# Transformer decoder layer with LoRA attention, RoPE and butterfly feed-forward network

A Trainium2 kernel in Tile, and a series of changes to it. Each change is traced through the code, then its result is given.

The kernel runs a software pipeline over steps `s`. In a steady step TensorE computes scores for `largest` (row maxima) and, 24 steps behind, for `weights`, where ScalarE takes `AF.Exp`; `weigh` then multiplies by V and columns of ones, and `turn_back` divides by the sum. Most projections, RoPE, output projection, layer norms and the feed-forward network are placed through `others` and `holes`, while the butterfly stages are folded into `wup` and `wdn` by a list of tasks whose `begin` parts are issued up to two tasks ahead. Weights, Q, K and V live mostly in `const` tiles, other activations in SBUF pools, and matmul results in PSUM pools that ScalarE or VectorE empties. Semaphores are derived from the traced order of reads and writes on each tile, and each listed engine keeps its traced order.

## The inputs

The reference program's inputs, by name, type and shape:

~~~text
L0_attn_query: float32 [16, 512, 256]
L0_attn_wq: float32 [256, 256]
L0_attn_wk: float32 [256, 256]
L0_attn_wv: float32 [256, 256]
L0_attn_wo: float32 [256, 256]
L0_attn_Aq: float32 [256, 8]
L0_attn_Bq: float32 [8, 256]
L0_attn_Av: float32 [256, 8]
L0_attn_Bv: float32 [8, 256]
L0_ffn_W_exp: float32 [256, 1024]
L0_ffn_b_exp: float32 [1024]
L0_ffn_up_weights: float32 [10, 512, 2, 2]
L0_ffn_up_bias: float32 [1024]
L0_ffn_down_weights: float32 [10, 512, 2, 2]
L0_ffn_W_con: float32 [1024, 256]
L0_ffn_b_con: float32 [256]
L0_ffn_down_bias: float32 [256]
~~~

## The kernel

This version passes the check below.

~~~python
from collections import deque
from contextlib import ExitStack
import numpy as np
import concourse.bass as bass
import concourse.tile as tile
from concourse import mybir
from concourse.masks import make_identity
from concourse._compat import with_exitstack
F32 = mybir.dt.float32
BF16 = mybir.dt.bfloat16
AF = mybir.ActivationFunctionType
ALU = mybir.AluOpType
PSUM = bass.MemoryType.PSUM
P = 128
NH = 16
DH = 16
HG = 32
NG = P // HG
NS = 10
NSP = 7
LN_EPS = 1e-5
MASKED = -float(2**30)
HUGE = 3.0e38
LORA_SCALE = 32.0 / 8.0
QK_SCALE = 1.0 / DH**0.5
BEHIND = 3
@with_exitstack
def decoder_layer(
    ctx: ExitStack,
    tc: tile.TileContext,
    x: bass.AP,
    xT: bass.AP,
    wq: bass.AP,
    wk: bass.AP,
    wv: bass.AP,
    wo: bass.AP,
    lora_in: bass.AP,
    wexpT: bass.AP,
    coef_up: bass.AP,
    coef_dn: bass.AP,
    up_bias: bass.AP,
    wcon: bass.AP,
    b_con: bass.AP,
    down_bias: bass.AP,
    rope: bass.AP,
    stages: bass.AP,
    out: bass.AP,
):
    nc = tc.nc
    B, T, D = x.shape
    NT = T // P
    NC = D // P
    DHID = wcon.shape[0]
    NHC = DHID // P
    DA = D + 1
    NQ = NC * 2
    const = ctx.enter_context(tc.tile_pool(name="const", bufs=1))
    small = ctx.enter_context(tc.tile_pool(name="small", bufs=2))
    ring2 = ctx.enter_context(tc.tile_pool(name="ring2", bufs=2))
    zpool = ctx.enter_context(tc.tile_pool(name="z", bufs=3))
    ppool = ctx.enter_context(tc.tile_pool(name="probs", bufs=3))
    hpool = ctx.enter_context(tc.tile_pool(name="hid", bufs=1))
    ps_w = ctx.enter_context(tc.tile_pool(name="ps_w", bufs=3, space=PSUM))
    ps_a = ctx.enter_context(tc.tile_pool(name="ps_a", bufs=1, space=PSUM))
    ps_b = ctx.enter_context(tc.tile_pool(name="ps_b", bufs=1, space=PSUM))
    ps_pv = ctx.enter_context(tc.tile_pool(name="ps_pv", bufs=1, space=PSUM))
    def bank(name, shape):
        return ps_w.tile(shape, F32, tag="w", name=name)
    wqk = const.tile([P, NC, 2 * D], F32, name="wqk")
    wv_sb = const.tile([P, NC, D], F32, name="wv_sb")
    wo_sb = const.tile([P, NC, D], F32, name="wo_sb")
    rope_sb = const.tile([P, 2, T], F32, name="rope_sb")
    lora = const.tile([8, 4, D], F32, name="lora")
    nc.scalar.dma_start(wqk[:, :, 0:D], wq.rearrange("(c p) e -> p c e", p=P))
    nc.sync.dma_start(lora, lora_in)
    xTs, zs = {}, {}
    def load_xT(b):
        xTs[b] = ring2.tile([P, NC, T], F32, tag="xT", name=f"xT_{b}")
        nc.sync.dma_start(xTs[b], xT[b].rearrange("(c p) t -> p c t", p=P))
    def load_x(b):
        zs[b] = zpool.tile([P, NT, D], F32, tag="z", name=f"z_{b}")
        nc.sync.dma_start(zs[b], x[b].rearrange("(t p) d -> p t d", p=P))
    load_xT(0)
    nc.scalar.dma_start(wqk[:, :, D : 2 * D], wk.rearrange("(c p) e -> p c e", p=P))
    nc.scalar.dma_start(wv_sb, wv.rearrange("(c p) e -> p c e", p=P))
    nc.sync.dma_start(rope_sb, rope)
    early = hpool.tile([P, NHC * T], F32, tag="h", name="early")
    ya = early[:, 0 : NHC * DA].rearrange("p (c d) -> p c d", d=DA)
    stage_bufs = {}
    def load_stages(pair):
        for i in range(2):
            side, c = divmod(2 * pair + i, NHC)
            if pair % 2 == 0:
                buf = small.tile([P, NSP, P], F32, tag="stg", name=f"stg_{side}_{c}")
            else:
                at = NHC * DA + i * NSP * P
                buf = early[:, at : at + NSP * P].rearrange("p (n q) -> p n q", q=P)
            nc.sync.dma_start(buf, stages[:, side, c])
            stage_bufs[side, c] = buf
    load_stages(0)
    nc.scalar.dma_start(ya, wexpT.rearrange("(c p) d -> p c d", p=P))
    load_stages(1)
    coefs = const.tile([P, 2, NS - NSP, NHC, 2], F32, name="coefs")
    ubias = const.tile([P, NHC], F32, name="ubias")
    wdn = const.tile([P, NHC, D], F32, name="wdn")
    bias2 = const.tile([P, 2, D], F32, name="bias2")
    def load_rest():
        nc.sync.dma_start(coefs[:, 0], coef_up)
        nc.sync.dma_start(coefs[:, 1], coef_dn)
        nc.sync.dma_start(ubias, up_bias)
        nc.sync.dma_start(wdn, wcon.rearrange("(c p) d -> p c d", p=P))
        nc.sync.dma_start(wo_sb, wo.rearrange("(c p) e -> p c e", p=P))
        nc.sync.dma_start(bias2[:, 0, :], b_con.partition_broadcast(P))
        nc.sync.dma_start(bias2[:, 1, :], down_bias.partition_broadcast(P))
    yb = const.tile([P, NHC, DA], F32, name="yb")
    wup = yb.rearrange("p c d -> p (c d)")[:, 0 : NC * DHID].rearrange(
        "p (c e) -> p c e", c=NC
    )
    hbias = const.tile([P, NHC], F32, name="hbias")
    causal = const.tile([P, T], F32, name="causal")
    nc.vector.memset(causal, 0.0)
    nc.gpsimd.affine_select(
        out=causal[:, T - P : T],
        in_=causal[:, T - P : T],
        pattern=[[-1, P]],
        compare_op=ALU.is_ge,
        fill=MASKED,
        base=0,
        channel_multiplier=1,
    )
    junk = const.tile([P, T], BF16, name="junk")
    ones_row = const.tile([NG, T], F32, name="ones_row")
    nc.vector.memset(ones_row, 1.0)
    zero_row = const.tile([NG, T], F32, name="zero_row")
    nc.vector.memset(zero_row, 0.0)
    ident = const.tile([P, P], F32, name="ident")
    make_identity(nc, ident)
    power = const.tile([P, NT], F32, name="power")
    nc.gpsimd.memset(power, -0.5)
    for n, w_sb in ((0, wqk), (2, wv_sb)):
        for c in range(NC):
            pl = bank(f"pl_{n}_{c}", [P, D])
            nc.tensor.matmul(
                pl, lora[:, n, c * P : (c + 1) * P], lora[:, n + 1, :], start=True, stop=True
            )
            nc.vector.scalar_tensor_tensor(
                w_sb[:, c, 0:D], pl, LORA_SCALE, w_sb[:, c, 0:D], ALU.mult, ALU.add
            )
    NR = 3
    qz, kz, vaugs, mxs = [], [], [], []
    for r in range(NR):
        qz.append([const.tile([P, 2, T], F32, name=f"qz{r}_{c}") for c in range(NC)])
        kz.append([const.tile([P, 2, T], F32, name=f"kz{r}_{c}") for c in range(NC)])
    for r in range(2):
        vaugs.append(const.tile([P, NT, NH, HG], F32, name=f"vaug{r}"))
    for c in range(NC):
        mxs.append(const.tile([P, NT, P], F32, name=f"mx{c}"))
    def slots(ap, first, count):
        return ap.rearrange("(g i) t -> g i t", i=HG)[:, first : first + count, :]
    def prepare_kz(r, engine):
        for c in range(NC):
            engine.memset(kz[r][c][:, 1, :], 0.0)
            nc.sync.dma_start(
                slots(kz[r][c][:, 1, :], 0, 1), ones_row.rearrange("g (o t) -> g o t", o=1)
            )
    def prepare_mx(c):
        nc.gpsimd.memset(mxs[c], 0.0)
    def prepare_vaug(r):
        nc.gpsimd.memset(vaugs[r][:, :, :, DH:HG], 1.0)
    prepare_kz(0, nc.gpsimd)
    def within_chunk(side, c, y, dst, cols):
        parts = {}
        def begin():
            parts["s"] = stage_bufs[side, c]
            parts["t"] = parts["s"][:, 0, :]
        def multiply(n):
            pb = bank(f"pb_{side}_{c}_{n}", [P, P])
            nc.tensor.matmul(pb, parts["s"][:, n, :], parts["t"], start=True, stop=True)
            t = small.tile([P, P], F32, tag="prod", name=f"prod_{side}_{c}_{n}", bufs=4)
            nc.scalar.copy(t, pb)
            parts["t"] = t
        def apply():
            pb = bank(f"pa_{side}_{c}", [P, cols])
            nc.tensor.matmul(pb, parts["t"], y[:, c, :], start=True, stop=True)
            nc.scalar.copy(dst[:, c, :], pb)
        def idle():
            pass
        yield begin, lambda: multiply(1)
        for n in range(2, NSP):
            yield idle, lambda n=n: multiply(n)
        yield idle, apply
    def in_turn(*tasks):
        return [t for several in zip(*tasks) for t in several]
    def across_chunks(side, s, c, src, dst, cols):
        other = c ^ (1 << (s - NSP))
        parts = {}
        def begin():
            t = small.tile([P, cols], F32, tag="cross", name=f"cross_{side}_{s}_{c}", bufs=3)
            nc.gpsimd.tensor_scalar(
                t, src[:, other, :], coefs[:, side, s - NSP, c, 1:2], None, ALU.mult
            )
            parts["t"] = t
        def rest():
            nc.vector.scalar_tensor_tensor(
                dst[:, c, :], src[:, c, :], coefs[:, side, s - NSP, c, 0:1], parts["t"],
                ALU.mult, ALU.add,
            )
        return begin, rest
    def up_done(d, half):
        pt = bank(f"ptw_{d}_{half}", [P, 4, P])
        for n in range(4):
            nc.tensor.transpose(pt[:, n, :], ya[:, 4 * half + n, d * P : (d + 1) * P], ident)
        nc.vector.tensor_copy(
            wup[:, d, half * 4 * P : (half + 1) * 4 * P],
            pt.rearrange("p n q -> p (n q)"),
        )
    def fold_tasks():
        yd = ya[:, :, 0:D]
        def idle():
            pass
        for c in range(0, NHC, 2):
            yield from in_turn(*(within_chunk(0, i, ya, yb, DA) for i in (c, c + 1)))
            yield idle, lambda c=c: load_stages(c // 2 + 2)
        for s in range(NSP, NS):
            src, dst = (yb, ya) if (s - NSP) % 2 == 0 else (ya, yb)
            for c in range(NHC):
                yield across_chunks(0, s, c, src, dst, DA)
        yield idle, lambda: nc.vector.tensor_add(
            hbias, ya[:, :, D : D + 1].rearrange("p c o -> p (c o)"), ubias
        )
        for d in range(NC):
            for half in range(2):
                yield idle, lambda d=d, half=half: up_done(d, half)
        for n, s in enumerate(range(NS - 1, NSP - 1, -1)):
            src, dst = (wdn, yd) if n % 2 == 0 else (yd, wdn)
            for c in range(NHC):
                yield across_chunks(1, s, c, src, dst, D)
        for c in range(0, NHC, 2):
            yield from in_turn(*(within_chunk(1, i, yd, wdn, D) for i in (c, c + 1)))
            if c < 4:
                yield idle, lambda c=c: load_stages(c // 2 + 6)
        yield idle, lambda: nc.vector.tensor_add(
            bias2[:, 0, :], bias2[:, 0, :], bias2[:, 1, :]
        )
    def project(b, side, c):
        pq = bank(f"pqk_{b}_{side}_{c}", [P, T])
        e = side * D + c * P
        for d in range(NC):
            nc.tensor.matmul(
                pq, wqk[:, d, e : e + P], xTs[b][:, d, :], start=(d == 0), stop=(d == NC - 1)
            )
        own = (qz, kz)[side][b % NR][c][:, 0, :]
        if side == 0:
            nc.vector.tensor_scalar(own, pq, QK_SCALE, None, ALU.mult)
        elif b == 0:
            nc.scalar.copy(own, pq)
        else:
            nc.vector.tensor_copy(own, pq)
        swap = ring2.tile([P, T], F32, tag="swap", name=f"swap_{b}_{side}_{c}", bufs=4)
        for e in range(2):
            nc.sync.dma_start(
                swap.rearrange("(i two) t -> i two t", two=2)[:, e, :],
                own.rearrange("(i two) t -> i two t", two=2)[:, 1 - e, :],
            )
        return swap
    def turn(b, side, c, step):
        swap = state["pr", b, side, c]
        z = (qz, kz)[side][b % NR][c]
        engine = nc.vector if b == 0 and side == 0 else nc.gpsimd
        if step == 0:
            engine.tensor_tensor(z[:, 0, :], z[:, 0, :], rope_sb[:, 0, :], ALU.mult)
            return
        if step == 1:
            engine.tensor_tensor(swap, swap, rope_sb[:, 1, :], ALU.mult)
            return
        engine.tensor_tensor(z[:, 0, :], z[:, 0, :], swap, ALU.add)
        if side == 0:
            nc.sync.dma_start(z[:, 1, :], z[:, 0, :])
            nc.sync.dma_start(
                slots(z[:, 1, :], 0, 1), zero_row.rearrange("g (o t) -> g o t", o=1)
            )
        else:
            for g in range(NG):
                odd = slice(HG * g + DH, HG * (g + 1))
                nc.sync.dma_start(z[odd, 1, :], z[odd, 0, :])
            nc.sync.dma_start(
                slots(z[:, 0, :], DH, 1), ones_row.rearrange("g (o t) -> g o t", o=1)
            )
    def project_v(b, t):
        pv = bank(f"pvv_{b}_{t}", [P, D])
        for d in range(NC):
            nc.tensor.matmul(
                pv,
                xTs[b][:, d, t * P : (t + 1) * P],
                wv_sb[:, d, :],
                start=(d == 0),
                stop=(d == NC - 1),
            )
        nc.scalar.copy(vaugs[b % 2][:, t, :, 0:DH], pv.rearrange("p (h i) -> p h i", i=DH))
    def largest(b, c, par, t, pair, other=0):
        n = (t + 1) * P
        pool, tag = (ps_b, "b") if other else (ps_a, "a")
        ps = pool.tile([P, 2, T], F32, tag=tag, name=f"pm_{b}_{c}_{par}_{t}_{pair}")
        q, k = qz[b % NR][c], kz[b % NR][c]
        mms = []
        for i in range(2):
            g = 2 * pair + i
            rows = slice(HG * g, HG * g + (HG if par else DH))
            mms.append(
                lambda i=i, rows=rows: nc.tensor.matmul(
                    ps[:, i, 0:n],
                    q[rows, par, t * P : n],
                    k[rows, par, 0:n],
                    start=True,
                    stop=True,
                )
            )
        def after():
            for i in range(2):
                g = 2 * pair + i
                col = HG * g + (0 if par else DH)
                nc.vector.tensor_tensor_reduce(
                    out=junk[:, 0:n],
                    in0=ps[:, i, 0:n],
                    in1=causal[:, T - n : T],
                    scale=-1.0,
                    scalar=HUGE,
                    op0=ALU.add,
                    op1=ALU.min,
                    accum_out=mxs[c][:, t, col : col + 1],
                )
        return mms, after
    def place_largest(b, c):
        pt = bank(f"ptm_{b}_{c}", [P, NT, P])
        for t in range(NT):
            nc.tensor.transpose(pt[:, t, :], mxs[c][:, t, :], ident)
        mT = ring2.tile([P, T], F32, tag="mT", name=f"mT_{b}_{c}", bufs=1)
        nc.scalar.copy(mT, pt.rearrange("p t q -> p (t q)"))
        q = qz[b % NR][c]
        nc.sync.dma_start(slots(q[:, 0, :], DH, 1), slots(mT, DH, 1))
        nc.sync.dma_start(slots(q[:, 1, :], 0, 1), slots(mT, 0, 1))
    state = {}
    def weights(b, c, par, k, pair, other=0):
        n = T - k * P
        pool, tag = (ps_a, "a") if other else (ps_b, "b")
        ps = pool.tile([P, 2, T], F32, tag=tag, name=f"pe_{b}_{c}_{par}_{k}_{pair}")
        qt, kt = qz[b % NR][c], kz[b % NR][c]
        if pair == 0:
            state["pT"] = ppool.tile([P, NG, T], F32, tag="pT", name=f"pT_{b}_{c}_{par}_{k}")
        pT = state["pT"]
        mms = []
        for i in range(2):
            g = 2 * pair + i
            rows = slice(HG * g, HG * g + (HG if par else DH + 1))
            mms.append(
                lambda i=i, rows=rows: nc.tensor.matmul(
                    ps[:, i, 0:n],
                    kt[rows, par, k * P : (k + 1) * P],
                    qt[rows, par, k * P : T],
                    start=True,
                    stop=True,
                )
            )
        def after():
            nc.scalar.activation(
                pT[:, 2 * pair : 2 * pair + 2, 0:n], ps[:, :, 0:n], AF.Exp
            )
            nc.gpsimd.affine_select(
                out=pT[:, 2 * pair : 2 * pair + 2, 0:P],
                in_=pT[:, 2 * pair : 2 * pair + 2, 0:P],
                pattern=[[0, 2], [1, P]],
                compare_op=ALU.is_ge,
                fill=0.0,
                base=0,
                channel_multiplier=-1,
            )
        return mms, after, pT
    def weigh(b, c, par, k, pT):
        if k == 0:
            state["po"] = ps_pv.tile([P, T], F32, tag="pv", name=f"po_{b}_{c}_{par}")
        po = state["po"]
        n = T - k * P
        for g in range(NG):
            h = 2 * NG * c + 2 * g + par
            nc.tensor.matmul(
                po[HG * g : HG * (g + 1), k * P : T],
                vaugs[b % 2][:, k, h, :],
                pT[:, g, 0:n],
                start=(k == 0),
                stop=(k == NT - 1),
            )
        if k == NT - 1:
            normalize_heads(b, c, par, po)
    def normalize_heads(b, c, par, po):
        if (c, par) == (0, 0):
            state["o", b] = ring2.tile([P, NT, NH, DH], F32, tag="o", name=f"o_{b}", bufs=1)
        oT = ring2.tile([P, T], F32, tag="oT", name=f"oT_{b}_{c}_{par}")
        nc.scalar.copy(oT, po)
        state["back", b, c, par] = oT
    def turn_back(b, c, par):
        oT = state.pop(("back", b, c, par))
        pt = bank(f"pto_{b}_{c}_{par}", [P, NT, P])
        for t in range(NT):
            nc.tensor.transpose(pt[:, t, :], oT[:, t * P : (t + 1) * P], ident)
        heads = pt.rearrange("p t (g i) -> p t g i", i=HG)
        rec = small.tile([P, NT, NG, 1], F32, tag="rec", name=f"rec_{b}_{c}_{par}")
        nc.vector.reciprocal(rec, heads[:, :, :, DH : DH + 1])
        o = state["o", b].rearrange("p t (c g two) i -> p t c g two i", c=NC, two=2)
        nc.vector.tensor_tensor(
            o[:, :, c, :, par, :],
            heads[:, :, :, 0:DH],
            rec.to_broadcast([P, NT, NG, DH]),
            ALU.mult,
        )
    def turn_heads(b, t):
        of = state["o", b][:, t, :, :].rearrange("p h i -> p (h i)")
        pc = bank(f"ptc_{b}_{t}", [P, NC, P])
        for c in range(NC):
            nc.tensor.transpose(pc[:, c, :], of[:, c * P : (c + 1) * P], ident)
        ocT = small.tile([P, NC, P], F32, tag="ocT", name=f"ocT_{b}_{t}", bufs=3)
        if b + 1 < B:
            nc.scalar.copy(ocT, pc)
        else:
            nc.vector.tensor_copy(ocT, pc)
        state["ocT", b, t] = ocT
    def project_out(b, t):
        ocT = state.pop(("ocT", b, t))
        pw = bank(f"pwo_{b}_{t}", [P, D])
        for c in range(NC):
            nc.tensor.matmul(
                pw, ocT[:, c, :], wo_sb[:, c, :], start=(c == 0), stop=(c == NC - 1)
            )
        z = zs[b]
        nc.vector.tensor_add(z[:, t, :], pw, z[:, t, :])
        stats_of(1, b, t)
    def stats_of(which, b, t):
        if t == 0:
            state["stats", which, b] = small.tile(
                [P, NT, 2], F32, tag=f"stats{which}", name=f"stats{which}_{b}"
            )
        bn = small.tile([P, nc.vector.BN_STATS_DIM], F32, tag="bn", name=f"bn{which}_{b}_{t}")
        nc.vector.bn_stats(bn, zs[b][:, t, :])
        nc.vector.bn_aggr(state["stats", which, b][:, t, :], bn)
    def spread(which, b, t0=0, t1=NT):
        stats = state["stats", which, b]
        if t0 == 0:
            state["norm", which, b] = small.tile(
                [P, 3, NT], F32, tag="norm", name=f"norm{which}_{b}"
            )
        norm = state["norm", which, b]
        ts = slice(t0, t1)
        nc.vector.tensor_scalar(norm[:, 0, ts], stats[:, ts, 1], LN_EPS, None, ALU.add)
        nc.gpsimd.tensor_tensor(norm[:, 1, ts], norm[:, 0, ts], power[:, ts], ALU.pow)
    def centre(which, b, t0=0, t1=NT):
        stats, norm = state["stats", which, b], state["norm", which, b]
        ts = slice(t0, t1)
        nc.vector.scalar_tensor_tensor(
            norm[:, 2, ts], stats[:, ts, 0], -1.0, norm[:, 1, ts], ALU.mult, ALU.mult
        )
        for t in range(t0, t1):
            nc.scalar.activation(
                zs[b][:, t, :],
                zs[b][:, t, :],
                AF.Identity,
                bias=norm[:, 2, t : t + 1],
                scale=norm[:, 1, t : t + 1],
            )
    def turn_x1(b, c):
        if c == 0:
            state["x1T", b] = ring2.tile([P, NC, T], F32, tag="x1T", name=f"x1T_{b}", bufs=1)
        pt = bank(f"pt1_{b}_{c}", [P, NT, P])
        for t in range(NT):
            nc.tensor.transpose(pt[:, t, :], zs[b][:, t, c * P : (c + 1) * P], ident)
        nc.vector.tensor_copy(
            state["x1T", b][:, c, :], pt.rearrange("p t q -> p (t q)")
        )
        if c == NC - 1:
            nc.gpsimd.tensor_tensor(
                zs[b],
                zs[b],
                bias2[:, 0:1, :].to_broadcast([P, NT, D]),
                ALU.add,
            )
    def hidden(b, hc):
        if hc == 0:
            state["h", b] = hpool.tile([P, NHC, T], F32, tag="h", name=f"h_{b}")
        ph = bank(f"ph_{b}_{hc}", [P, T])
        for c in range(NC):
            nc.tensor.matmul(
                ph,
                wup[:, c, hc * P : (hc + 1) * P],
                state["x1T", b][:, c, :],
                start=(c == 0),
                stop=(c == NC - 1),
            )
        h = state["h", b][:, hc, :]
        if b + 1 == B:
            nc.scalar.activation(h, ph, AF.Gelu, bias=hbias[:, hc : hc + 1])
        elif hc % 2 == 0:
            nc.vector.tensor_copy(h, ph)
        else:
            nc.scalar.copy(h, ph)
    def gelus(b):
        h = state["h", b]
        for hc in range(NHC):
            nc.scalar.activation(
                h[:, hc, :], h[:, hc, :], AF.Gelu, bias=hbias[:, hc : hc + 1]
            )
    def contract(b, t, half):
        if half == 0:
            state["py"] = bank(f"py_{b}_{t}", [P, D])
        py = state["py"]
        for hc in range(half * NHC // 2, (half + 1) * NHC // 2):
            nc.tensor.matmul(
                py,
                state["h", b][:, hc, t * P : (t + 1) * P],
                wdn[:, hc, :],
                start=(hc == 0),
                stop=(hc == NHC - 1),
            )
        if half == 1:
            nc.vector.tensor_add(zs[b][:, t, :], py, zs[b][:, t, :])
            stats_of(2, b, t)
    def store(b):
        nc.sync.dma_start(out[b].rearrange("(t p) d -> p t d", p=P), zs[b])
    def finish_tile(b, t):
        spread(2, b, t, t + 1)
        centre(2, b, t, t + 1)
        nc.sync.dma_start(out[b, t * P : (t + 1) * P, :], zs[b][:, t, :])
    per = 2 * NT * NQ
    behind = 2 * NT * BEHIND
    end = B * per + behind
    last = end + 8
    head = 2
    others = {s: [] for s in range(-head, last)}
    holes = {}
    chains = [(c, side) for c in range(NC) for side in range(2)]
    def add(s, f, *args):
        others[s].append(lambda: f(*args))
    def start_projection(b, side, c):
        state["pr", b, side, c] = project(b, side, c)
    for c, side in chains:
        start_projection(0, side, c)
    for c, side in chains:
        for step in range(3):
            add(2 if c and side == 0 else c - head, turn, 0, side, c, step)
    for t in range(NT):
        add(-head + t // 2, project_v, 0, t)
    add(-1, load_rest)
    for r in range(1, NR):
        add(r, prepare_kz, r, nc.gpsimd)
    for i in range(2):
        add(4 + i, prepare_mx, i)
        add(6 + i, prepare_vaug, i)
    for b in range(B):
        s = b * per
        if b > 0:
            for t, at in enumerate((0, 0, 1, 17)):
                add(s + at, project_v, b, t)
        if b + 1 < B:
            add(s, load_xT, b + 1)
            holes.setdefault(s + 10, [])
            for i, (c, side) in enumerate(chains):
                holes[s + 10].append(
                    lambda b=b, side=side, c=c: start_projection(b + 1, side, c)
                )
                for step in range(3):
                    add(s + 11 + 3 * i + step, turn, b + 1, side, c, step)
        add(s + 8, load_x, b)
        add(s + 17, place_largest, b, 0)
        add(s + 33, place_largest, b, 1)
        for n, at in enumerate((35, 43, 54, 59)):
            add(s + at if s + at < end else end + 1, turn_back, b, n // 2, n % 2)
        if b + 1 < B:
            for t in range(NT):
                add(s + (60, 60, 60, 61)[t], turn_heads, b, t)
                add(s + (61, 62, 63, 63)[t], project_out, b, t)
            add(s + 63, spread, 1, b)
            add(s + 64, centre, 1, b)
            for c in range(NC):
                add(s + 66, turn_x1, b, c)
        if b + 2 < B:
            for hc in range(NHC):
                add(s + 67 + hc, hidden, b, hc)
            holes.setdefault(s + 74, []).insert(0, lambda b=b: gelus(b))
            for t in range(NT):
                for half in range(2):
                    at = (76, 78, 80, 82, 84, 88, 89, 90)[2 * t + half]
                    add(s + at, contract, b, t, half)
            add(s + 90, spread, 2, b)
            add(s + 91, centre, 2, b)
            add(s + 91, store, b)
    y, z = B - 2, B - 1
    for hc in range(NHC):
        add(B * per + 3 + 5 * hc // 2, hidden, y, hc)
    add(end + 1, gelus, y)
    for t in range(NT):
        add(end + 2 if t < 3 else end + 3, turn_heads, z, t)
        add(end + 3, project_out, z, t)
    add(end + 3, spread, 1, z)
    add(end + 3, centre, 1, z)
    for t in range(NT):
        for half in range(2):
            add(end + 4, contract, y, t, half)
    add(end + 4, spread, 2, y)
    for c in range(NC):
        add(end + 5, turn_x1, z, c)
    for hc in range(NHC):
        add(end + 5, hidden, z, hc)
    add(end + 6, centre, 2, y)
    add(end + 6, store, y)
    for t in range(NT):
        for half in range(2):
            add(end + 7, contract, z, t, half)
        add(end + 7, finish_tile, z, t)
    fold = list(fold_tasks())
    upto = per * 2
    ahead = 0
    given = 0
    due = deque()
    for s in range(-head, last):
        first, second = [], []
        m, e = s, s - behind
        has_m, has_e = 0 <= m < B * per, 0 <= e < B * per
        for halves in ((0, 1) if has_m != has_e else (0,)):
            if has_m != has_e and s % 2:
                break
            if has_e:
                n, u = divmod(e, 2 * NT)
                b, c, par = n // NQ, n % NQ // 2, n % 2
                k, pair = u // 2, (u + halves) % 2
                mms, after, pT = weights(b, c, par, k, pair, halves)
                first += mms
                second.append(after)
                if pair == 1:
                    due.append((s, (b, c, par, k, pT)))
            if has_m:
                n, u = divmod(m, 2 * NT)
                b, c, par = n // NQ, n % NQ // 2, n % 2
                k, pair = u // 2, (u + halves) % 2
                mms, after = largest(b, c, par, NT - 1 - k, 1 - pair, halves)
                first += mms
                second.append(after)
        for f in first + second:
            f()
        while due and due[0][0] + 2 <= s:
            weigh(*due.popleft()[1])
        for f in others[s]:
            f()
        for f in holes.get(s, ()):
            f()
        to = 5 * (s + head + 1) if s < 0 else 10 + (len(fold) - 10) * (s + 1) // upto
        while given < min(to, len(fold)):
            while ahead < min(given + 3, len(fold)):
                fold[ahead][0]()
                ahead += 1
            fold[given][1]()
            given += 1
def butterfly_coefficients(w, transposed):
    n = 2 * w.shape[1]
    laid = []
    for s in range(NSP, w.shape[0]):
        bit, pair = pairs_of(n, s)
        other = w[s, pair, 1 - bit, bit] if transposed else w[s, pair, bit, 1 - bit]
        laid.append(np.stack([w[s, pair, bit, bit], other], axis=-1))
    laid = np.stack(laid).reshape(-1, n // P, P, 2)
    return np.ascontiguousarray(laid.transpose(2, 0, 1, 3))
def pairs_of(n, s):
    unit = np.arange(n)
    stride = 1 << s
    return (unit >> s) & 1, (unit // (2 * stride)) * stride + unit % stride
def stage_matrices(w, transposed):
    n = 2 * w.shape[1]
    unit = np.arange(n)
    order = range(NSP) if transposed else range(NSP - 1, -1, -1)
    laid = np.zeros((P, n // P, NSP, P), np.float32)
    for place, s in enumerate(order):
        bit, pair = pairs_of(n, s)
        row, chunk = unit % P, unit // P
        partner = row ^ (1 << s)
        straight = transposed if place == 0 else not transposed
        laid[row, chunk, place, row] = w[s, pair, bit, bit]
        if straight:
            laid[row, chunk, place, partner] = w[s, pair, bit, 1 - bit]
        else:
            laid[partner, chunk, place, row] = w[s, pair, bit, 1 - bit]
    return laid
def rope_table(length):
    i = np.arange(0, DH, 2, dtype=np.float32) / np.float32(DH)
    theta = np.arange(length, dtype=np.float32)[:, None] / np.float32(10000.0) ** i[None, :]
    cos, sin = np.cos(theta), np.sin(theta)
    table = np.stack([np.stack([cos, cos], -1), np.stack([-sin, sin], -1)], axis=1)
    table = table.reshape(length, 2, DH).astype(np.float32).transpose(2, 1, 0)
    return np.tile(table, (P // DH, 1, 1))
def kernel(**inputs):
    import concourse.bacc as bacc
    from concourse.bass_utils import run_bass_kernel_spmd
    given = {k: np.asarray(v) for k, v in inputs.items()}
    attn = {k[len("L0_attn_") :]: v for k, v in given.items() if k.startswith("L0_attn_")}
    ffn = {k[len("L0_ffn_") :]: v for k, v in given.items() if k.startswith("L0_ffn_")}
    x = attn["query"]
    feeds = {
        "x": x,
        "xT": x.transpose(0, 2, 1),
        "wq": attn["wq"],
        "wk": attn["wk"],
        "wv": attn["wv"],
        "wo": attn["wo"],
        "lora": np.stack([attn["Aq"].T, attn["Bq"], attn["Av"].T, attn["Bv"]], axis=1),
        "wexpT": np.concatenate([ffn["W_exp"].T, ffn["b_exp"][:, None]], axis=1),
        "coef_up": butterfly_coefficients(ffn["up_weights"], False),
        "coef_dn": butterfly_coefficients(ffn["down_weights"], True),
        "up_bias": ffn["up_bias"].reshape(-1, P).T,
        "wcon": ffn["W_con"],
        "b_con": ffn["b_con"],
        "down_bias": ffn["down_bias"],
        "rope": rope_table(x.shape[1]),
        "stages": np.stack(
            [stage_matrices(ffn["up_weights"], False), stage_matrices(ffn["down_weights"], True)],
            axis=1,
        ),
    }
    nc = bacc.Bacc("TRN2", target_bir_lowering=False, num_devices=1)
    arrays, args = {}, []
    for name, a in feeds.items():
        a = np.ascontiguousarray(a)
        arrays[f"in_{name}"] = a
        args.append(
            nc.dram_tensor(
                f"in_{name}", a.shape, mybir.dt.from_np(a.dtype), kind="ExternalInput"
            ).ap()
        )
    out = nc.dram_tensor("out_y", x.shape, F32, kind="ExternalOutput").ap()
    E = mybir.EngineType
    with tile.TileContext(nc) as tc, tc.manual_schedule(
        engines={E.PE, E.DVE, E.Activation, E.Pool, E.SP}
    ):
        decoder_layer(tc, *args, out)
    r = run_bass_kernel_spmd(nc, [arrays], core_ids=[0])
    return r.results[0]["out_y"]
~~~

## The check

Each version is built for the chip and then run in the instruction-level simulator with its race detector on. The run must end, and the outputs must be finite and agree with the reference within bounds. A version can fail by a data race (a PSUM bank conflict among them), a semaphore race, a deadlock, NaN or inf, wrong values, a read of memory that it has not written, or a refusal by the build. The simulator fills memory that was never written with NaN and refuses most reads of bytes that still belong to an earlier tile. Tile gives a tile its slot at its first write; tiles of one tag take their slots in the order in which the code first writes them, while other ready work may be reordered; a deadlock over slots is found when the kernel is built.

## Change 1, to the kernel above

This one passes the check and is taken as given; a later change starts from it.

~~~diff
--- before.py
+++ after.py
@@ -206,6 +206,18 @@
                 ALU.mult, ALU.add,
             )
         return begin, rest
+    def all_across(side, y, cols):
+        stages = range(NSP, NS) if side == 0 else range(NS - 1, NSP - 1, -1)
+        for s in stages:
+            bit = 1 << (s - NSP)
+            for c in range(NHC):
+                if not c & bit:
+                    yield across_chunks(side, s, c, y, cols)
+                    yield across_chunks(side, s, c | bit, y, cols)
+    def mixed(one, two):
+        one, two = list(one), list(two)
+        keyed = [((i + 0.5) / len(q), n, t) for n, q in enumerate((one, two)) for i, t in enumerate(q)]
+        return [t for _, _, t in sorted(keyed, key=lambda k: k[:2])]
     def up_done(d, half):
         pt = bank(f"ptw_{d}_{half}", [P, 4, P])
         for n in range(4):
~~~

## Change 2, to the kernel above

~~~diff
--- before.py
+++ after.py
@@ -129,9 +129,9 @@
         channel_multiplier=1,
     )
     junk = const.tile([P, T], BF16, name="junk")
-    ones_row = const.tile([NG, T], F32, name="ones_row")
+    fixed = const.tile([HG + NG, T], F32, name="fixed")
+    ones_row, zero_row = fixed[0:NG, :], fixed[HG : HG + NG, :]
     nc.vector.memset(ones_row, 1.0)
-    zero_row = const.tile([NG, T], F32, name="zero_row")
     nc.vector.memset(zero_row, 0.0)
     ident = const.tile([P, P], F32, name="ident")
     make_identity(nc, ident)
~~~

The change replaces the tiles `ones_row` and `zero_row` by two four-partition slices of one tile, `fixed`, starting at partitions 0 and `HG`. Two things are to be checked: whether the DMAs in `prepare_kz` and `turn` read only partitions of `fixed` that the matching memset wrote, and whether a slice starting at partition `HG` is a legal operand for that memset and the later `rearrange`.

`fixed` is `[HG + NG, T]`, so 36 partitions. `nc.vector.memset(ones_row, 1.0)` writes partitions 0 to 3 and `nc.vector.memset(zero_row, 0.0)` writes 32 to 35, each over all `T` columns. `prepare_kz` and the side-1 branch of `turn` send `ones_row`, and the side-0 branch sends `zero_row`. Each source view covers the 4 by `T` elements that its memset wrote. Both memsets are traced before `prepare_kz(0, nc.gpsimd)`, so every DMA waits for its rows. Partitions 4 to 31 stay unwritten and no view names them.

`fixed[HG : HG + NG, :]` starts at partition 32, the start of a quadrant, and at column 0 of the row. The Trainium skill, page "SBUF — State Buffer", takes an operand's partitions from dim 0, which must step exactly one row; this slice does. The `rearrange` to `"g (o t) -> g o t"` only splits the free dimension with `o=1`, so `g` remains dim 0 with four consecutive partitions. One tile of `T` fp32 columns replaces two, so `const` needs fewer bytes per partition.

Verdict: it passes the check.

Result: the version passed the check.

## Change 3, on top of change 1

~~~diff
--- before.py
+++ after.py
@@ -191,18 +191,18 @@
         yield idle, apply
     def in_turn(*tasks):
         return [t for several in zip(*tasks) for t in several]
-    def across_chunks(side, s, c, src, dst, cols):
+    def across_chunks(side, s, c, y, cols):
         other = c ^ (1 << (s - NSP))
         parts = {}
         def begin():
             t = small.tile([P, cols], F32, tag="cross", name=f"cross_{side}_{s}_{c}", bufs=3)
-            nc.gpsimd.tensor_scalar(
-                t, src[:, other, :], coefs[:, side, s - NSP, c, 1:2], None, ALU.mult
+            nc.scalar.activation(
+                t, y[:, other, :], AF.Identity, scale=coefs[:, side, s - NSP, c, 1:2]
             )
             parts["t"] = t
         def rest():
             nc.vector.scalar_tensor_tensor(
-                dst[:, c, :], src[:, c, :], coefs[:, side, s - NSP, c, 0:1], parts["t"],
+                y[:, c, :], y[:, c, :], coefs[:, side, s - NSP, c, 0:1], parts["t"],
                 ALU.mult, ALU.add,
             )
         return begin, rest
@@ -226,34 +226,29 @@
             wup[:, d, half * 4 * P : (half + 1) * 4 * P],
             pt.rearrange("p n q -> p (n q)"),
         )
-    def fold_tasks():
-        yd = ya[:, :, 0:D]
-        def idle():
-            pass
-        for c in range(0, NHC, 2):
-            yield from in_turn(*(within_chunk(0, i, ya, yb, DA) for i in (c, c + 1)))
-            yield idle, lambda c=c: load_stages(c // 2 + 2)
-        for s in range(NSP, NS):
-            src, dst = (yb, ya) if (s - NSP) % 2 == 0 else (ya, yb)
-            for c in range(NHC):
-                yield across_chunks(0, s, c, src, dst, DA)
+    def idle():
+        pass
+    def all_within(side, y, cols):
+        for pair in range(NHC // 2):
+            yield from in_turn(
+                *(within_chunk(side, c, y, y, cols) for c in (2 * pair, 2 * pair + 1))
+            )
+            if 4 * side + pair + 2 < NHC:
+                yield idle, lambda n=4 * side + pair + 2: load_stages(n)
+    def fold_end():
+        yield from all_across(0, ya, DA)
         yield idle, lambda: nc.vector.tensor_add(
             hbias, ya[:, :, D : D + 1].rearrange("p c o -> p (c o)"), ubias
         )
         for d in range(NC):
             for half in range(2):
                 yield idle, lambda d=d, half=half: up_done(d, half)
-        for n, s in enumerate(range(NS - 1, NSP - 1, -1)):
-            src, dst = (wdn, yd) if n % 2 == 0 else (yd, wdn)
-            for c in range(NHC):
-                yield across_chunks(1, s, c, src, dst, D)
-        for c in range(0, NHC, 2):
-            yield from in_turn(*(within_chunk(1, i, yd, wdn, D) for i in (c, c + 1)))
-            if c < 4:
-                yield idle, lambda c=c: load_stages(c // 2 + 6)
         yield idle, lambda: nc.vector.tensor_add(
             bias2[:, 0, :], bias2[:, 0, :], bias2[:, 1, :]
         )
+    def fold_tasks():
+        first = mixed(all_within(0, ya, DA), all_across(1, wdn, D))
+        return first, mixed(all_within(1, wdn, D), fold_end())
     def project(b, side, c):
         pq = bank(f"pqk_{b}_{side}_{c}", [P, T])
         e = side * D + c * P
@@ -625,8 +620,15 @@
         for half in range(2):
             add(end + 7, contract, z, t, half)
         add(end + 7, finish_tile, z, t)
-    fold = list(fold_tasks())
-    upto = per * 2
+    first, second = fold_tasks()
+    fold = first + second
+    tasks_at = {s: 5 * (s + head + 1) for s in range(-head, 0)}
+    for s in range(behind):
+        tasks_at[s] = 5 * head + (len(first) - 5 * head) * (s + 1) // behind
+    weight = [(5, 3, 4, 1, 3, 1, 2, 1)[s % 8] for s in range(behind, 2 * per)]
+    for s in range(behind, 2 * per):
+        done = sum(weight[: s - behind + 1])
+        tasks_at[s] = len(first) + -(-len(second) * done // sum(weight))
     ahead = 0
     given = 0
     due = deque()
@@ -661,7 +663,7 @@
             f()
         for f in holes.get(s, ()):
             f()
-        to = 5 * (s + head + 1) if s < 0 else 10 + (len(fold) - 10) * (s + 1) // upto
+        to = tasks_at.get(s, len(fold))
         while given < min(to, len(fold)):
             while ahead < min(given + 3, len(fold)):
                 fold[ahead][0]()
~~~

The change runs the butterfly stages in place, moves the cross product to ScalarE, and interleaves the two sides' fold tasks through `mixed` with a new task schedule. Two things are to be checked: whether the `begin` for chunk `c | bit` reads `y[:, c, :]` before the `rest` for `c` overwrites it, and whether `load_rest` fills `coefs` and `wdn` before the first `all_across(1, wdn, D)` task reads them.

`mixed` sorts 60 tasks of `all_within(0, ya, DA)` and 24 of `all_across(1, wdn, D)` by `(i + 0.5) / len(q)`. The first cross task (`s` = 9, `c` = 0, `bit` = 4) lands at index 1 and its partner, chunk 4, at index 5. The loop issues `begin` up to index `given + 2`. The `rest` of index 1 runs at `given` = 1, the `begin` of index 5 at `given` = 3. The partner therefore reads `wdn[:, 0, :]` after it was overwritten, which is a fault.

An earlier one comes first. `tasks_at[-2]` is 5, so folding starts in step -2. At `given` = 0 the loop issues the `begin` of indices 0, 1 and 2. Index 1 is `nc.scalar.activation` on `wdn[:, 4, :]`, with its scale from `coefs`. The DMAs into both tiles are in `load_rest`, which `add(-1, load_rest)` traces one step later.

Dependencies follow traced order, so the DMA into `wdn` is held behind this read instead of preceding it. ScalarE reads bytes of `wdn` that nothing has written, before index 5 is reached.

Verdict: it reads memory that it has not written, or goes out of bounds.

Result: the version read memory that it had not written, or went out of bounds.

~~~text
RuntimeError: Attempt to read data for sbuf tensor wdn_109 (id: 17) accessed memory that's uninitialized
~~~

## Change 4, to the kernel above

~~~diff
--- before.py
+++ after.py
@@ -250,12 +250,7 @@
                 pq, wqk[:, d, e : e + P], xTs[b][:, d, :], start=(d == 0), stop=(d == NC - 1)
             )
         own = (qz, kz)[side][b % NR][c][:, 0, :]
-        if side == 0:
-            nc.vector.tensor_scalar(own, pq, QK_SCALE, None, ALU.mult)
-        elif b == 0:
-            nc.scalar.copy(own, pq)
-        else:
-            nc.vector.tensor_copy(own, pq)
+        nc.vector.tensor_copy(own, pq)
         swap = ring2.tile([P, T], F32, tag="swap", name=f"swap_{b}_{side}_{c}", bufs=4)
         for e in range(2):
             nc.sync.dma_start(
@@ -266,14 +261,13 @@
     def turn(b, side, c, step):
         swap = state["pr", b, side, c]
         z = (qz, kz)[side][b % NR][c]
-        engine = nc.vector if b == 0 and side == 0 else nc.gpsimd
         if step == 0:
-            engine.tensor_tensor(z[:, 0, :], z[:, 0, :], rope_sb[:, 0, :], ALU.mult)
+            nc.gpsimd.tensor_tensor(z[:, 0, :], z[:, 0, :], rope_sb[:, 0, :], ALU.mult)
             return
         if step == 1:
-            engine.tensor_tensor(swap, swap, rope_sb[:, 1, :], ALU.mult)
+            nc.gpsimd.tensor_tensor(swap, swap, rope_sb[:, 1, :], ALU.mult)
             return
-        engine.tensor_tensor(z[:, 0, :], z[:, 0, :], swap, ALU.add)
+        nc.gpsimd.tensor_tensor(z[:, 0, :], z[:, 0, :], swap, ALU.add)
         if side == 0:
             nc.sync.dma_start(z[:, 1, :], z[:, 0, :])
             nc.sync.dma_start(
@@ -418,10 +412,7 @@
         for c in range(NC):
             nc.tensor.transpose(pc[:, c, :], of[:, c * P : (c + 1) * P], ident)
         ocT = small.tile([P, NC, P], F32, tag="ocT", name=f"ocT_{b}_{t}", bufs=3)
-        if b + 1 < B:
-            nc.scalar.copy(ocT, pc)
-        else:
-            nc.vector.tensor_copy(ocT, pc)
+        nc.scalar.copy(ocT, pc)
         state["ocT", b, t] = ocT
     def project_out(b, t):
         ocT = state.pop(("ocT", b, t))
~~~

The change makes `project` evacuate every projection with one plain VectorE copy, runs every `turn` on GpSimd, and copies every `ocT` on ScalarE. Two things are to be checked: whether the scores that reach `AF.Exp` still carry the factor `QK_SCALE`, and whether every operand of the `nc.gpsimd.tensor_tensor` calls in `turn` lies in SBUF.

`QK_SCALE` is `1.0 / DH**0.5`, which is 0.25 for `DH` = 16. The version it starts from applies it in one line, the side-0 `nc.vector.tensor_scalar(own, pq, QK_SCALE, None, ALU.mult)`. After the diff, `nc.vector.tensor_copy(own, pq)` stands there. `kernel` passes `attn["wq"]` and the LoRA factors unscaled, `rope_table` holds plain cosines and sines, and `nc.scalar.activation` with `AF.Exp` has no scale. Every score is therefore four times too large.

`largest` takes its maxima from the same `qz` and `kz`, so the subtracted maximum grows alike and `AF.Exp` receives 4(s - m). A key one unit below the maximum gets a relative weight of e^-4 = 0.018 where e^-1 = 0.368 is due. The division by the sum in `turn_back` does not undo a change of exponent, so the attention weights are wrong.

In `turn` the operands are `z` from `qz` or `kz`, `rope_sb` and `swap`, tiles of `const` and `ring2`, all in SBUF. PSUM is read by VectorE for `pq` and ScalarE for `pc`. That place holds; the outputs are finite but wrong.

Verdict: it gives wrong values.

Result: the version gave wrong values.

~~~text
output 0 (16, 512, 256): relative error 6.040e-01 (under 2e-2 is asked for); farthest at (10, 110, 146): -2.426276683807373 for 0.9343729615211487
~~~
